# A change to a kernel

A Trainium2 kernel in raw Bass for eight cores. Each change is traced through the code before it is run; then its result is given, and at the end why.

## The inputs

From the reference program:

~~~python
kernel_name = 'mk_decoder_postln_d1_seqx_r4_a499a9'
~~~

The reference program's inputs, by name, type and shape, before any split over the cores:

~~~text
x: float32 [16, 256, 512]
ctx_2048: float32 [16, 256, 512]
L0_attn_Wqg: float32 [512, 3072]
L0_attn_Wkv: float32 [512, 3072]
L0_attn_Wo: float32 [2048, 512]
L0_attn_ls_iaw: float32 [16]
L0_attn_ls_hws: float32 [16]
L0_xattn_gamma: float32 []
L0_ffn_gate_up_packed: int32 [2816, 64]
L0_ffn_gate_up_scales: float16 [4, 2816]
L0_ffn_down_packed: int32 [512, 176]
L0_ffn_down_scales: float16 [11, 512]
~~~

## The kernel

This version passes the check below. Parts that the changes do not touch are left out, as marked.

~~~python
from contextlib import ExitStack
import numpy as np
import concourse.bass as bass
from concourse import mybir
P = 128
ALU = mybir.AluOpType
ACT = mybir.ActivationFunctionType
AXX = mybir.AxisListType.X
F32 = mybir.dt.float32
F16 = mybir.dt.float16
U16 = mybir.dt.uint16
I32 = mybir.dt.int32
BYTES = {F32: 4, F16: 2, U16: 2, I32: 4}
HI, LO = 0, 1
# ... lines 15 to 26 left out
class Memory:
    def __init__(self, nc, stack):
        self.nc, self.stack = nc, stack
# ... lines 30 to 33 left out
    def view(self, region, shape, dt=F32, at=0):
        count = int(np.prod(shape[1:]))
        flat = self.regions[region][:, at // 4:(at + count * BYTES[dt]) // 4]
        flat = flat if dt is F32 else flat.bitcast(dt)
        names = "abcdef"[:len(shape) - 1]
        if len(names) == 1:
            return flat
        return flat.rearrange(f"p ({' '.join(names)}) -> p {' '.join(names)}", **dict(zip(names, shape[1:])))
    def sb(self, name, shape, dt=F32):
        return self.stack.enter_context(self.nc.sbuf_tensor(name, shape, dt))
    def sem(self, name):
        return self.stack.enter_context(self.nc.semaphore(name))
def attention_phase(nc, mem, xs, ident, ident16, x, w_qg, w_kv, w_o, ls_iaw, ls_hws, fw):
# ... lines 47 to 49 left out
    DK = w_qg.shape[1] // H - DV
    TT = T // P
    KT = D // P
    HG = 4
    NG = H // HG
    HC = DK + DV
    QK, VC = 2 * HG * DK, HG * DV
# ... lines 57 to 67 left out
    STAGES, FIRST = 4, 8
# ... lines 69 to 128 left out
    s_xhi = sem("xT_high")
# ... lines 130 to 133 left out
    s_silu = sem("silu_done")
# ... lines 135 to 142 left out
    s_tqk = sem("qk_transposed")
    s_qkT = sem("qkT_ready")
    s_sim = sem("scores_ready")
    s_rel = sem("relu_done")
# ... lines 147 to 149 left out
    s_ags = sem("aggregate_squares")
    s_ass = sem("aggregate_sums")
    s_asm = sem("aggregate_sums_guarded")
    s_ari = sem("aggregate_rsqrt")
    s_ann = sem("aggregate_norm")
    s_ath = sem("aggregate_tanh")
    s_acr = sem("aggregate_scale_part")
    s_acc = sem("aggregate_scale")
# ... lines 158 to 162 left out
    s_oT = sem("oT_ready")
# ... lines 164 to 173 left out
    ORDER = ((0, 0), (0, 1), (1, 0), (1, 1), (2, 0), (3, 0), (2, 1), (3, 1))
    S = len(ORDER)
# ... lines 176 to 180 left out
    LAST_STEP = S - 1
# ... lines 182 to 190 left out
    SPLITS = [w_stages(0) + w_stages(1)[:BEFORE - FIRST], w_stages(1)[BEFORE - FIRST:6], w_stages(1)[6:] + wo_stages(0),
              w_stages(2)[:5], w_stages(2)[5:] + wo_stages(1), w_stages(3), wo_stages(2), wo_stages(3)]
    assert len(SPLITS[0]) == BEFORE
    ALL_STAGES = [x for part in SPLITS for x in part]
# ... lines 195 to 199 left out
    def stage_pieces(kind, i, kt, m, n):
# ... lines 201 to 204 left out
        at = [m * HG * DK, 2 * HG * DK + (1 - m) * VC]
        return [
            (heads[:, :, 0:DK], [w[i % 2][:, c, kt, at[0]:at[0] + HG * DK].rearrange("p (h c) -> p h c", h=HG)
                                 for c in (HI, LO)]),
            (heads[:, :, DK:HC], [w[i % 2][:, c, kt, at[1]:at[1] + VC].rearrange("p (h c) -> p h c", h=HG)
                                  for c in (HI, LO)]),
        ]
    def sync(sp, asides):
        def load_x(b):
            sp.dma_start(xs[:, b], x[b].rearrange("(t p) d -> p t d", p=P)).then_inc(s_xin[b], 16)
        def load_weights(first, last):
            for n, (kind, i, kt, m) in list(enumerate(ALL_STAGES))[first:last]:
                if n >= FIRST:
                    sp.wait_ge(s_wlo, n - (FIRST if n < FIRST + STAGES else STAGES) + 1)
# ... lines 219 to 223 left out
                sp.dma_start(dst, src).then_inc(s_stage[slot_of(n)], 16)
# ... lines 225 to 227 left out
        sp.dma_start(ls[:, 0:H], ls_iaw.rearrange("(a h) -> a h", a=1)).then_inc(s_ls, 16)
        sp.dma_start(ls[:, H:2 * H], ls_hws.rearrange("(a h) -> a h", a=1)).then_inc(s_ls, 16)
        load_weights(4, FIRST)
        load_x(1)
        fw.load_scales(sp)
        at = FIRST
        for s, aside in enumerate(asides):
            last = min(sum(len(part) for part in SPLITS[:s + 1]) + STAGES - 1, len(ALL_STAGES))
            load_weights(at, last)
            aside()
            at = last
        load_weights(at, len(ALL_STAGES))
    def tensor(pe):
        def transpose_x(b, t):
            for kt in range(KT):
                ins = nc.tensor.transpose(x_bank.get((b, t), tr)[:, kt * P:(kt + 1) * P],
# ... lines 244 to 260 left out
        def project(s, kind, t):
# ... lines 262 to 266 left out
            elif kind == 0:
                pe.wait_ge(s_silu, TT * (s - 1) + t + 1)
# ... lines 269 to 280 left out
        def transpose_qk(s, t, out):
# ... lines 282 to 284 left out
            elif out:
                pe.wait_ge(s_oT, TT * (s - 1))
# ... lines 287 to 294 left out
            ins.then_inc(s_tqk, 1)
        def scores(a, pair):
            if pair == 0:
                pe.wait_ge(s_qkT, TT * a + 2)
            if a == LAST_STEP and pair == 1:
                pe.wait_ge(s_silu, TT * S)
            else:
                after(pe, s_rel, 4 * a + 2 * pair)
# ... lines 303 to 310 left out
        def aggregate(a, pair):
# ... lines 312 to 314 left out
            if not (a == LAST_STEP and pair == 1):
                after(pe, s_ags, 2 * a + pair)
# ... lines 317 to 324 left out
        def transpose_o(u, t, attend, bank_used):
# ... lines 326 to 329 left out
            if t == 1:
                pe.wait_ge(s_oT, TT * u + 1)
            elif attend:
                pe.wait_ge(s_qkT, TT * (u + 2))
            else:
                pe.wait_ge(s_oT, TT * u)
# ... lines 336 to 341 left out
        def project_out(u, gap):
            k, b = ORDER[u]
            begins = u == 0 or ENDS[u - 1]
            pe.wait_ge(s_oT, TT * u + 2)
# ... lines 346 to 358 left out
        def second():
# ... lines 360 to 365 left out
            scores(0, 0)
            project(1, 2, 0)
            scores(0, 1)
# ... lines 369 to 374 left out
        def step(s, gap=no_gap, bank_used=None):
# ... lines 376 to 382 left out
            scores(a, 0)
            gap(0)
            project(s, 0, 1)
            scores(a, 1)
# ... lines 387 to 391 left out
            if s == LAST_STEP:
# ... lines 393 to 401 left out
        def tail(gap):
            a, u = S - 1, S - 2
            scores(a, 0)
            scores(a, 1)
            gap(0)
            aggregate(a, 0)
            transpose_o(u, 0, True, None)
            gap(1)
            aggregate(a, 1)
            transpose_o(u, 1, True, None)
            gap(2)
            project_out(u, gap)
            gap(3)
            transpose_o(a, 0, False, None)
            gap(4)
            transpose_o(a, 1, False, None)
            gap(5)
            project_out(a, lambda n: gap(n + PROJECTING))
            gap(6)
# ... lines 421 to 435 left out
        return step, tail
    def scalar(act):
        def split_weights(s, parts, of=4):
            for n, (kind, i, kt, m) in stages_of(s, parts, of):
                act.wait_ge(s_stage[slot_of(n)], 16 * slot_loads(n))
                for src, dst in stage_pieces(kind, i, kt, m, n):
                    ins = nc.scalar.activation(dst[HI], src, ACT.Copy, scale=WS)
                ins.then_inc(s_whi, 1)
        def chunk(s, kind, t):
# ... lines 445 to 447 left out
            if s > 0 or kind == 0:
                after(act, s_nat, 4 * s + j - 1 if s > 1 or kind == 1 else 4 * (s - 1) + j + 1)
                nc.scalar.activation(raw[:, t, :], bank[:], ACT.Copy).then_inc(s_raw, 1)
            if s == 1 and kind == 0:
                act.wait_ge(s_ssq, 2 + t + 1)
            elif kind == 0:
# ... lines 454 to 457 left out
        def gates(s, t):
            act.wait_ge(s_pp, 6 * s + 4 + t + 1)
            after(act, s_om, 2 * (s - 1))
            g = gate[:, s % 2, t, :]
            bank = (first[2] if s == 0 else pp)[t]
            nc.scalar.activation(g, bank[:], ACT.Silu, scale=1.0 / WS).then_inc(s_silu, 1)
            act.wait_ge(s_silu, TT * s + t + 1)
            nc.scalar.activation(g, g, ACT.Tanh).then_inc(s_gate, 1)
        def attention(a, pair, gap=no_gap):
            act.wait_ge(s_sim, 2 * a + pair + 1)
            for e in range(2):
                h = HG * ORDER[a][0] + 2 * pair + e
                nc.scalar.activation(att[:, pair, e, :], score_banks(a, pair)[e][:], ACT.Relu, bias=bias[:, h:h + 1],
                                     scale=AS / (WS * WS)).then_inc(s_rel, 1)
            gap(0)
            for e in range(2):
                act.wait_ge(s_rel, 4 * a + 2 * pair + e + 1)
                nc.scalar.activation(att[:, pair, e, :], att[:, pair, e, :], ACT.Square).then_inc(s_asq, 1)
        def aggregate_out(a, pair, proj):
            act.wait_ge(s_pv, 2 * a + pair + 1)
            after(act, s_o, 2 * (a - 1) + pair + 1)
            bank = value_bank(a, pair)
            nc.scalar.activation(agg[:, pair, :, :], bank[:].rearrange("p t e d -> p t (e d)"),
                                 ACT.Copy).then_inc(s_agc, 1)
            if proj:
                act.wait_ge(s_ssq, 4 * (a + 1) + 2 + pair + 1)
            else:
                after(act, s_ass, 2 * (a - 1) + pair + 1)
            nc.scalar.activation(sq[:, pair, :], bank[:].rearrange("p t e d -> p (t e d)"),
                                 ACT.Square).then_inc(s_ags, 1)
        def aggregate_tanh(a, pair):
            act.wait_ge(s_ann, 2 * a + pair + 1)
            nc.scalar.activation(ath[:, pair, :, :], ann[:, pair, :, :], ACT.Tanh,
                                 scale=1.0 / AGS).then_inc(s_ath, 1)
        def x_high(b, t):
            act.wait_ge(s_xtr, TT * b + t + 1)
            nc.scalar.activation(xT[HI][:, :, b * T + t * P:b * T + (t + 1) * P],
                                 x_bank.get((b, t), tr)[:].rearrange("p (k t) -> p k t", k=KT),
                                 ACT.Copy).then_inc(s_xhi, 1)
        def step(s, gap=no_gap):
            a, u = s - 1, s - 2
            if s == 0:
                x_high(1, 0)
                chunk(0, 0, 0)
                chunk(0, 0, 1)
                x_high(1, 1)
                chunk(0, 1, 0)
                chunk(0, 1, 1)
                gates(0, 0)
                chunk(1, 0, 0)
                chunk(1, 0, 1)
                gates(0, 1)
# ... lines 510 to 512 left out
            if s == 1:
# ... lines 514 to 518 left out
                gates(1, 0)
                split_weights(1, [0])
                aggregate_out(0, 0, True)
                gates(1, 1)
                split_weights(1, [1])
                aggregate_out(0, 1, True)
                aggregate_tanh(0, 0)
                split_weights(1, [2])
                return
            if s > 2:
                aggregate_tanh(u, 1)
            chunk(s, 0, 0)
            if s == 2:
                attention(a, 0, lambda n: aggregate_tanh(u, 1))
# ... lines 533 to 535 left out
            gap(0)
            chunk(s, 0, 1)
            attention(a, 1)
            split_weights(s, [0])
            chunk(s, 1, 0)
# ... lines 541 to 563 stand in the diff
        split_weights(-1, range(2, 4), BEFORE)
        act.wait_ge(s_lsb, 1)
        nc.scalar.activation(els[:], lsb, ACT.Exp).then_inc(s_els, 1)
        split_weights(-1, range(4, BEFORE), BEFORE)
        act.wait_ge(s_cch, 4)
        return step, tail
    def gpsimd(pool):
# ... lines 571 to 600 left out
        def step(s):
# ... lines 602 to 606 left out
            if a >= 0:
                aggregate_rsqrt(a, 0)
                scale_gate(a, 0)
                if s == LAST_STEP:
                    row_rsqrt(0)
# ... lines 612 to 619 stand in the diff
            scale_gate(a, 1)
            gap(1)
            row_rsqrt(1)
        return step, tail
    def vector(dve):
        def split_weights(s, parts, of=4):
            for n, (kind, i, kt, m) in stages_of(s, parts, of):
                dve.wait_ge(s_whi, n + 1)
                for src, dst in stage_pieces(kind, i, kt, m, n):
                    ins = nc.vector.scalar_tensor_tensor(out=dst[LO], in0=src, scalar=WS, in1=dst[HI],
                                                         op0=ALU.mult, op1=ALU.subtract)
                ins.then_inc(s_wlo, 1)
        def x_low(b, t):
            dve.wait_ge(s_xhi, TT * b + t + 1)
            nc.vector.tensor_tensor(xT[LO][:, :, b * T + t * P:b * T + (t + 1) * P],
                                    x_bank.get((b, t), tr)[:].rearrange("p (k t) -> p k t", k=KT),
                                    xT[HI][:, :, b * T + t * P:b * T + (t + 1) * P], ALU.subtract).then_inc(s_xT, 1)
        def copy_qkT(a, t):
            dve.wait_ge(s_tqk, TT * a + t + 1)
            nc.vector.tensor_copy(qkT[:].rearrange("p a c t -> p (a c) t")[:, :, t * P:(t + 1) * P],
                                  tr16.rearrange("p (j t) -> p j t", t=P)).then_inc(s_qkT, 1)
        def copy_oT(u, t):
            dve.wait_ge(s_tro, TT * u + t + 1)
            nc.vector.tensor_copy(oT[:].rearrange("p a h t -> p (a h) t")[:, :, t * P:(t + 1) * P],
                                  tr16.rearrange("p (j t) -> p j t", t=P)).then_inc(s_oT, 1)
        def sum_squares(s, j):
            heads = 2 * HG if j < 2 else HG
            dve.wait_ge(s_sq, 4 * s + j + 1)
            nc.vector.tensor_reduce(ssq[:, j, 0:heads], sq[:, j % 2, :].rearrange("p (h c) -> p h c", h=heads),
                                    AXX, ALU.add).then_inc(s_ssq, 1)
            dve.wait_ge(s_ssq, 4 * s + j + 1)
            nc.vector.tensor_scalar(ssq[:, j, 0:heads], ssq[:, j, 0:heads], (EPS * WS) ** 2, None,
                                    ALU.max).then_inc(s_ssm, 1)
        def norm(s, j):
            heads, t = (2 * HG if j < 2 else HG), j % 2
            dve.wait_ge(s_rno, 4 * s + j + 1)
            rows = raw[:, t, :]
            scale = rno[:, j, 0:heads].unsqueeze(2).broadcast_to([P, heads, 512 // heads])
            if j >= 2:
                rows = first[1][t][:] if s == 0 else rows
                nc.vector.tensor_tensor(v_n[:, s % 2, t, :].rearrange("p (h c) -> p h c", h=heads),
                                        rows.rearrange("p (h c) -> p h c", h=heads), scale, ALU.mult).then_inc(s_nat, 1)
                return
            nc.vector.tensor_tensor(rows.rearrange("p (h c) -> p h c", h=heads),
                                    rows.rearrange("p (h c) -> p h c", h=heads), scale, ALU.mult).then_inc(s_nrm, 1)
            dve.wait_ge(s_nrm, 2 * s + j + 1)
            nc.vector.tensor_copy(qk_n[:, t, HI, :], rows).then_inc(s_nhi, 1)
            dve.wait_ge(s_nhi, 2 * s + j + 1)
            nc.vector.tensor_tensor(qk_n[:, t, LO, :], rows, qk_n[:, t, HI, :], ALU.subtract).then_inc(s_nat, 1)
        def aggregate_sums(a, pair):
            dve.wait_ge(s_ags, 2 * a + pair + 1)
            nc.vector.tensor_reduce(ass[:, pair].rearrange("p t e -> p (t e)"),
                                    sq[:, pair, :].rearrange("p (j d) -> p j d", d=DV), AXX,
                                    ALU.add).then_inc(s_ass, 1)
            dve.wait_ge(s_ass, 2 * a + pair + 1)
            nc.vector.tensor_scalar(ass[:, pair], ass[:, pair], (EPS * AGS) ** 2, None,
                                    ALU.max).then_inc(s_asm, 1)
        def aggregate_norm(a, pair):
            dve.wait_ge(s_ari, 2 * a + pair + 1)
            nc.vector.tensor_tensor(ann[:, pair], ass[:, pair], ari[:, pair], ALU.mult).then_inc(s_ann, 1)
        def aggregate_scale(a, pair):
            dve.wait_ge(s_ath, 2 * a + pair + 1)
            nc.vector.tensor_tensor(acr[:, pair], ath[:, pair], ari[:, pair], ALU.mult).then_inc(s_acr, 1)
            h = HG * ORDER[a][0] + 2 * pair
            dve.wait_ge(s_acr, 2 * a + pair + 1)
            nc.vector.tensor_tensor(acc[:, pair], acr[:, pair],
                                    ehw[:, h:h + 2].unsqueeze(1).broadcast_to([P, TT, 2]),
                                    ALU.mult).then_inc(s_acc, 1)
        def output(a, pair):
            cols = slice(pair * 2 * DV, (pair + 1) * 2 * DV)
            dve.wait_ge(s_cg, 2 * a + pair + 1)
            dve.wait_ge(s_agc, 2 * a + pair + 1)
            nc.vector.tensor_tensor(agg[:, pair], agg[:, pair], gate[:, a % 2, :, cols], ALU.mult).then_inc(s_om, 1)
            dve.wait_ge(s_om, 2 * a + pair + 1)
            nc.vector.tensor_copy(o_n[:, :, HI, cols], agg[:, pair]).then_inc(s_ohi, 1)
            dve.wait_ge(s_ohi, 2 * a + pair + 1)
            nc.vector.tensor_tensor(o_n[:, :, LO, cols], agg[:, pair], o_n[:, :, HI, cols],
                                    ALU.subtract).then_inc(s_o, 1)
        def residual(u):
            b = ORDER[u][1]
            dve.wait_ge(s_y, RESIDUALS[u] + 1)
            after(dve, s_z, TT * RESIDUALS[u])
            for t in range(TT):
                nc.vector.scalar_tensor_tensor(out=xs[:, b, t, :], in0=y[t][:], scalar=1.0 / (WS * WS),
                                               in1=xs[:, b, t, :], op0=ALU.mult, op1=ALU.add).then_inc(s_z, 1)
        def row_variance(b):
            for t in range(TT):
                dve.wait_ge(s_z, TT * RESIDUALS[LAST[b]] + t + 1)
                nc.vector.bn_stats(st6[:, t, :], xs[:, b, t, :]).then_inc(s_st, 1)
            dve.wait_ge(s_st, TT * (b + 1))
            nc.vector.memset(held[:], 0.0)
            for t in range(TT):
                nc.vector.bn_aggr(mv[:, t, :], st6[:, t, :]).then_inc(s_mv, 1)
            for t in range(TT):
                dve.wait_ge(s_mv, TT * b + t + 1)
                nc.vector.tensor_scalar(vre[:, t:t + 1], mv[:, t, 1:2], LN_EPS, None, ALU.add).then_inc(s_vre, 1)
        def layernorm(b):
            dve.wait_ge(s_rst, b + 1)
            for t in range(TT):
                nc.vector.tensor_scalar(xs[:, b, t, :], xs[:, b, t, :], mv[:, t, 0:1], rst[:, t:t + 1],
                                        ALU.subtract, ALU.mult).then_inc(s_x1, 1)
        def step(s, gap=no_gap):
            a, u = s - 1, s - 2
            proj, attend, out = s < S, 0 <= a < S, u >= 0
            if s == 0:
                x_low(1, 0)
                sum_squares(0, 0)
                sum_squares(0, 1)
                x_low(1, 1)
                norm(0, 0)
                norm(0, 1)
                sum_squares(0, 2)
                sum_squares(0, 3)
                copy_qkT(0, 0)
                sum_squares(1, 0)
                norm(0, 2)
                norm(0, 3)
                sum_squares(1, 1)
                norm(1, 0)
                copy_qkT(0, 1)
                norm(1, 1)
                return
            if s == 1:
                sum_squares(1, 2)
                split_weights(0, [0, 1])
                sum_squares(1, 3)
                copy_qkT(1, 0)
                norm(1, 2)
                split_weights(0, [2, 3])
                norm(1, 3)
                split_weights(1, [0])
                aggregate_sums(0, 0)
                copy_qkT(1, 1)
                split_weights(1, [1])
                aggregate_norm(0, 0)
                aggregate_scale(0, 0)
                split_weights(1, [2])
                aggregate_sums(0, 1)
                output(0, 0)
                return
            if out:
                aggregate_norm(u, 1)
                aggregate_scale(u, 1)
# ... lines 763 to 768 stand in the diff
            if out:
                copy_oT(u, 0)
            gap(2)
            norm(s, 1)
            sum_squares(s, 2)
# ... lines 774 to 776 left out
            if out:
                copy_oT(u, 1)
            gap(3)
            norm(s, 2)
            sum_squares(s, 3)
            split_weights(s, [1])
            aggregate_sums(a, 0)
            norm(s, 3)
            aggregate_norm(a, 0)
# ... lines 786 to 799 stand in the diff
            split_weights(s, [3])
# ... lines 801 to 827 stand in the diff
            gap(6)
            copy_oT(a, 1)
            gap(7)
            residual(a)
            row_variance(1)
            gap(8)
            layernorm(1)
# ... lines 835 to 846 left out
        nc.vector.tensor_scalar(c_qk[:, :, 0, :], r_in[:].rearrange("p (g h) -> p g h", g=NG), WS, None,
                                ALU.mult).then_inc(s_cch, 1)
        dve.wait_ge(s_cch, 4)
        split_weights(-1, range(6, BEFORE), BEFORE)
        return step, tail
    phase = Phase(sync, tensor, scalar, gpsimd, vector)
    phase.S, phase.TT, phase.z_all = S, TT, TT * RESIDUALS[S]
    phase.s_silu, phase.s_rel, phase.s_ags, phase.s_oT = s_silu, s_rel, s_ags, s_oT
    phase.s_z, phase.s_x1, phase.s_wlo, phase.stages = s_z, s_x1, s_wlo, len(ALL_STAGES)
    return phase
class FfnWeights:
    VS = 2.0 ** -14
    XS = 64.0
    HS = 1.0 / 64
    DS = 1.0 / (HS * VS)
    GROUPS = 2
    VALUE, SCALE, HIGH, LOW = range(4)
    def __init__(self, nc, mem, ident16, gate_up_packed, gate_up_scales, down_packed, down_scales):
        KT, HALF, words = gate_up_packed.shape
        J, _, down_words = down_packed.shape
        I, D = 2 * words, 4 * down_words
# ... lines 868 to 871 left out
        self.KT, self.J, self.I, self.D = KT, J, I, D
# ... lines 873 to 877 left out
        self.gu_sc = mem.view("scores", [P, 2 * J * P], F16)[0:KT]
        self.dn_scale = mem.view("wo", [P, J, D], F16)
        self.w_gu = mem.view("w0", [P, 2, KT, I], F16)
        self.w_dn = mem.view("w1", [P, 2, J, D], F16)
# ... lines 882 to 897 left out
    def load_scales(self, sp):
        sp.dma_start(self.gu_sc, self.gate_up_scales).then_inc(self.s_sld, 16)
    def load_gate_up(self, sp):
        for half in range(2):
            sp.dma_start(self.gu_pk[half * P // 2:(half + 1) * P // 2], self.gate_up_packed.rearrange("g b c -> b g c")
                         ).then_inc(self.s_gpk, 16)
    def load_down(self, sp):
        for half in range(2):
            sp.dma_start(self.dn_pk[half * P // 2:(half + 1) * P // 2], self.down_packed.rearrange("j b c -> b j c")
                         ).then_inc(self.s_dpk, 16)
        sp.dma_start(self.dn_scale, self.down_scales.rearrange("(a j) o -> a j o", a=1).broadcast_to([P, self.J, self.D])
                     ).then_inc(self.s_dsc, 16)
    def transpose_scales(self, pe, bank):
        pe.wait_ge(self.s_sld, 16)
        KT, J = self.KT, self.J
        bank16 = bank[:].bitcast(F16)
# ... lines 914 to 917 left out
    def copy_scales(self, act, bank):
        act.wait_ge(self.s_str, 1)
        bank16 = bank[:].bitcast(F16)
        scales = bank16[:, 0:2 * self.J * self.KT].rearrange("p (h j g) -> p h j g", h=2, g=self.KT)
        for h in range(2):
            ins = self.nc.scalar.activation(self.gu_scale[:, h, :, :], scales[:, h, :, :], ACT.Copy,
# ... lines 924 to 931 left out
    def digits(self, chunk):
# ... lines 933 to 936 left out
        value = self.w_dn[:, HI, a:b, :]
        rows = value.rearrange("p j (e c) -> p j e c", e=2)
        return value.rearrange("p j o -> p (j o)"), [(e, self.dn_words[:, a:b, :], rows[:, :, e, :]) for e in range(2)]
    def decode(self, eng, chunk, stage):
# ... lines 941 to 960 left out
        elif stage == self.SCALE:
# ... lines 962 to 969 left out
        elif stage == self.HIGH:
            eng.wait_ge(self.s_prod, t + 1)
            nc.scalar.activation(value, self.dn_prod[:, t % 2, 0:size], ACT.Copy).then_inc(self.s_dhi, 1)
        else:
            _, a, b = self.CHUNKS[chunk]
            eng.wait_ge(self.s_dhi, t + 1)
            nc.gpsimd.tensor_tensor(self.w_dn[:, LO, a:b, :].rearrange("p j o -> p (j o)"),
                                    self.dn_prod[:, t % 2, 0:size], value, ALU.subtract).then_inc(self.s_dlo, 1)
def cross_phase(nc, mem, xs, ident, fw, before, ctx_in, gamma):
    UNITS, _, L = ctx_in.shape
    DQ = 32
    HU = P // DQ
    LT = L // P
# ... lines 983 to 986 left out
    SLOTS = HU * LT
# ... lines 988 to 992 left out
    PAIR = 2 * LT
    TT = xs.shape[2]
    assert L == 512 and UNITS == 4
# ... lines 996 to 998 left out
        return mem.sem("c_" + name)
    def sems(name, count=2):
        return [sem(f"{name}{u}") for u in range(count)]
    def loaded(sems, u):
# ... lines 1003 to 1009 stand in the diff
    wide = mem.view("x_parts", [P, LT, HU, DQ], at=2048)
    wide_flat = mem.view("x_parts", [P, LT, P], at=2048)
    stk_x = [mem.view("raw", [P, HU, L], F16), mem.view("qk", [P, HU, L], F16),
             mem.view("gate", [P, HU, L], F16), mem.view("gate", [P, HU, L], F16, at=4096)]
    stk_c = mem.view("stacks", [P, UNITS, HU, L], F16)
    X_ROWS, C_ROWS = (HI, HI, LO), (HI, LO, HI)
    STACKED = 16 * len(X_ROWS) * HU
    vT = sb("vT", [P, UNITS, LT - LTS, HU, P])
    vT_hi = sb("vT_hi", [P, UNITS, LTS, HU, P], F16)
    vT_lo = sb("vT_lo", [P, UNITS, LTS, HU, DQ], F16)
    w_hi = mem.view("v", [P, W_RING, L], F16)
    w_lo = mem.view("v", [P, W_RING, L], F16, at=4096)
    wgt = mem.view("scores", [P, 2, LT, L])
    mx = sb("mx", [P, 2, SLOTS])
    m16 = sb("m16", [SLOTS, 2, P], F16)
# ... lines 1025 to 1038 left out
    s_stkc, s_stkx = sems("ctx_stacked", UNITS), sems("x_stacked", UNITS)
    s_mrow = sems("maxima_row_loaded")
    s_chi, s_clo = sem("ctx_high"), sem("ctx_parts_ready")
    s_xhi, s_xlo = sem("x_high"), sem("x_parts_ready")
# ... lines 1043 to 1055 left out
    END_AT = dict(copy0=5, copy1=11, pick=13, invert=13, widen=14, spread=15, attention=17, residual=18,
                  stats=19, moments=20, guard=20, rsqrt=20, norm=23)
    def ending(s, i, what):
        u, at = divmod(SLOTS * (s - 2) + i - END_AT[what], SLOTS)
        return u if at == 0 and has(u) else None
    def x_unit(u):
        return xs[:, u // TT, u % TT, :]
# ... lines 1063 to 1069 left out
    for chunk, first in enumerate(CHUNKS_AT, EARLY_CHUNKS):
        for stage in range(fw.SCALE if chunk < fw.GU_CHUNKS else fw.LOW + 1):
            plan = DECODE_AT[ENGINE.get(stage, ON_VECTOR)]
            plan.setdefault(first + STAGE_AT[stage], []).append((chunk, stage))
    def decode_at(engine, eng, s, i):
        for chunk, stage in DECODE_AT[engine].get(SLOTS * s + i, ()):
            fw.decode(eng, chunk, stage)
    def sync(sp):
        def load_gamma():
            sp.dma_start(gam[:], gamma.rearrange("(p c) -> p c", c=1).broadcast_to([P, 1])).then_inc(s_gam, 16)
        def load_ctx(u):
            if u >= 2:
                sp.wait_ge(s_clo, u - 1)
                sp.wait_ge(s_ctr, u - 1)
            sp.dma_start(cx[:, u % 2, :], ctx_in[u]).then_inc(s_cin[u % 2], 16)
        def stack(u, parts, ready, stk, rows, stacked):
            sp.wait_ge(ready, u + 1)
            for g, part in enumerate(rows):
                for h in range(HU):
                    sp.dma_start(stk[g * DQ:(g + 1) * DQ, h, :],
                                 parts[h * DQ:(h + 1) * DQ, u % 2, part, :]).then_inc(stacked[u], 16)
# ... lines 1091 to 1097 stand in the diff
                         m16[:, u % 2, :]).then_inc(s_mrow[u % 2], 16)
        return load_gamma, load_ctx, stack_ctx, stack_x, maxima_row
    def tensor(pe):
        def transpose_ctx(u):
            pe.wait_ge(*loaded(s_cin, u))
            for lt in range(LT):
                at = slice(lt * P, (lt + 1) * P)
                ins = nc.tensor.transpose(tr[:, at], cx[:, u % 2, at], ident[:])
            ins.then_inc(s_ctr, 1)
        def scores(u, j):
            h, qt = divmod(j, LT)
            if j == 0:
                pe.wait_ge(s_stkc[u], STACKED)
                pe.wait_ge(s_stkx[u], STACKED)
                if u == 0:
                    pe.wait_ge(before.s_rel, 4 * before.S)
            after(pe, s_mx, SLOTS * u + j - 1)
            nc.tensor.matmul(score[j % 2][:], stk_x[u][0:KS, h, qt * P:(qt + 1) * P], stk_c[0:KS, u, h, :],
                             start=True, stop=True).then_inc(s_sc, 1)
        def transpose_maxima(u):
            pe.wait_ge(s_mx, SLOTS * (u + 1))
            pe.wait_ge(before.s_oT, before.TT * before.S)
            after(pe, s_m16, u)
            nc.tensor.transpose(tr[0:SLOTS, 0:P], mx[:, u % 2, :], ident[:]).then_inc(s_mtr, 1)
        def scores_T(u, j):
            h, lt = divmod(j, LT)
            if j == 0:
                pe.wait_ge(*loaded(s_mrow, u))
                if u == 0:
                    pe.wait_ge(s_cst, 2)
                    pe.wait_ge(before.s_ags, 2 * before.S)
            after(pe, s_exp, SLOTS * u + j - 1)
            nc.tensor.matmul(scoreT[j % 2][:], stk_c[0:KS + 1, u, h, lt * P:(lt + 1) * P],
                             stk_x[u][0:KS + 1, h, :], start=True, stop=True).then_inc(s_scT, 1)
        def weigh(u, j):
            h, lt = divmod(j, LT)
            first, last = j % PAIR == 0, j % PAIR == PAIR - 1
            if j == 0:
                pe.wait_ge(s_vlo, u + 1)
                if u == 0:
                    pe.wait_ge(before.s_z, before.z_all)
# ... lines 1139 to 1149 left out
            else:
                pe.wait_ge(s_exp, SLOTS * u + j + 1)
                ins = nc.tensor.matmul(bank[:], vT[:, u, lt - LTS, h, :], wgt[:, h % 2, lt, :], start=first, stop=last)
                ins.then_inc(s_pv if last else s_wd, 1)
        def step(s, slots):
            for i in slots:
                if has(s):
                    scores(s, i)
# ... lines 1158 to 1165 left out
                if u is not None:
# ... lines 1167 to 1170 left out
                    if u == 0:
                        pe.wait_ge(before.s_ags, 2 * before.S)
# ... lines 1173 to 1184 left out
    def scalar(act):
        def ctx_high(u):
            act.wait_ge(*loaded(s_cin, u))
            if u >= 2:
                act.wait_ge(s_stkc[u - 2], STACKED)
            nc.scalar.activation(c_parts[:, u % 2, HI, :], cx[:, u % 2, :], ACT.Copy).then_inc(s_chi, 1)
        def x_high(u):
# ... lines 1192 to 1198 stand in the diff
                act.wait_ge(s_cst, 2)
            for h in range(HU):
                at = slice(h * DQ, (h + 1) * DQ)
                nc.scalar.activation(vT_hi[:, u, :, h, at], tiles[:, 0:LTS, h, :], ACT.Copy)
                ins = nc.scalar.activation(vT[:, u, :, h, at], tiles[:, LTS:, h, :], ACT.Copy)
# ... lines 1204 to 1216 left out
        def step(s, slots):
            for i in slots:
# ... lines 1219 to 1221 left out
                if i == 2 and has(s - 1):
# ... lines 1223 to 1226 left out
                    nc.scalar.activation(m16[:, u % 2, :], tr[0:SLOTS, 0:P], ACT.Copy).then_inc(s_m16, 1)
                if SLOTS * s + i in X_AT:
                    x_high(UNITS - TT + X_AT.index(SLOTS * s + i))
                for pair in range(2):
                    u = ending(s, i, f"copy{pair}")
                    if u is not None:
# ... lines 1233 to 1237 left out
                        nc.scalar.activation(val[mine, :], pv[pair][mine, :], ACT.Copy)
                        nc.scalar.activation(wsum[others, :], pv[pair][others, :], ACT.Copy).then_inc(s_vc, 1)
                u = ending(s, i, "widen")
                if u is not None:
                    act.wait_ge(s_ri, u + 1)
                    after(act, s_inv, u)
                    if u == 0:
                        act.wait_ge(s_stkx[UNITS - 1], STACKED)
                    nc.scalar.activation(wide, inverse[:].unsqueeze(3).broadcast_to([P, LT, HU, DQ]),
                                         ACT.Copy).then_inc(s_wide, 1)
                decode_at(ON_SCALAR, act, s, i)
        return ctx_high, x_high, copy_values, step
    def gpsimd(pool):
# ... lines 1251 to 1264 left out
            nc.gpsimd.affine_select(out=pick[:], in_=pick[:], compare_op=ALU.not_equal, fill=1.0, base=base,
                                    pattern=[[-DQ, HU]], channel_multiplier=1).then_inc(s_pk, 1)
        def ctx_low(u):
            pool.wait_ge(s_chi, u + 1)
            nc.gpsimd.tensor_tensor(c_parts[:, u % 2, LO, :], cx[:, u % 2, :], c_parts[:, u % 2, HI, :],
# ... lines 1270 to 1276 stand in the diff
            n = h * LTS + lt
            pool.wait_ge(s_exp, SLOTS * u + j + 1)
            if u >= ROUNDED_BY_VECTOR:
                pool.wait_ge(s_whi, HU * LTS * (u - ROUNDED_BY_VECTOR) + n + 1)
            nc.gpsimd.tensor_tensor(w_lo[:, n % W_RING, :], wgt[:, h % 2, lt, :], w_hi[:, n % W_RING, :],
# ... lines 1282 to 1295 left out
    def vector(dve):
# ... lines 1297 to 1312 left out
        def end_unit(f, what):
            x = x_unit(f)
# ... lines 1315 to 1318 left out
            elif what == "attention":
                dve.wait_ge(s_inv, f + 1)
                nc.vector.tensor_tensor(attn[:], val[:], inv[:], ALU.mult).then_inc(s_on, 1)
            elif what == "residual":
# ... lines 1323 to 1327 left out
            elif what == "stats":
                dve.wait_ge(s_z, f + 1)
                nc.vector.bn_stats(st6[:], x).then_inc(s_st, 1)
            elif what == "moments":
# ... lines 1332 to 1334 left out
            elif what == "guard":
                dve.wait_ge(s_mv, f + 1)
                nc.vector.tensor_scalar(vre[:], mv[:, 1:2], LN_EPS, None, ALU.add).then_inc(s_vre, 1)
            elif what == "norm":
# ... lines 1339 to 1352 left out
    phase = Phase(sync, tensor, scalar, gpsimd, vector)
    phase.SLOTS, phase.UNITS = SLOTS, UNITS
    phase.EXPS_END = SLOTS * (UNITS + 1) + T_AT
    phase.ALL = SLOTS * (UNITS + 1) + END_AT["norm"] + 1
    phase.s_vlo, phase.s_mx, phase.s_exp, phase.s_vc, phase.s_on = s_vlo, s_mx, s_exp, s_vc, s_on
    phase.s_m16, phase.s_x2 = s_m16, s_x2
    return phase
def ffn_phase(nc, mem, xs, ident, fw, before, out):
    B, TT_B, D = xs.shape[1:]
    TT = B * TT_B
# ... lines 1363 to 1371 left out
    def small(shape):
        at = small_at[0]
        small_at[0] += 4 * int(np.prod(shape[1:]))
        return mem.view("w0", shape, at=at)
    def sem(name):
        return mem.sem("f_" + name)
    xT = mem.view("ctx", [P, 2, KT, TT * P], F16)
    part = [mem.view("wo", [P, 2, 2, TB], at=2 * J * D), mem.view("stage", [P, 2, 2, TB], at=2 * 4 * fw.CHUNK)]
    GU = 4
    gu = mem.view("stacks", [P, GU, 2, TB])
    hid = mem.view("out", [P, 2, TB], at=J * D)
    kept = [mem.view(region, [P, 2, TB], F16, at=2 * 2 * TB * i) for region in ("raw", "qk", "out_t") for i in range(4)]
# ... lines 1384 to 1393 left out
    WIDE = PAIRS * [at >= before.EXPS_END for at in TILE_SLOTS].index(True)
# ... lines 1395 to 1398 left out
    s_xtr, s_xhi, s_xlo = sem("x2_transposed"), sem("xT_high"), sem("xT_ready")
# ... lines 1400 to 1419 left out
    def unit_at(g):
        return [u for u, at in enumerate(TRANSPOSE_AT) if at == g]
    def sync(sp):
        for t in range(TT):
            sp.wait_ge(s_out, t + 1)
            sp.dma_start(out.rearrange("(t p) d -> t p d", p=P)[t], z[:, t, :]).then_inc(s_sto, 16)
        sp.wait_ge(s_sto, 16 * TT)
    def tensor(pe):
        def transpose_x(u):
            pe.wait_ge(before.s_x2, u + 1)
            if u == 0:
                pe.wait_ge(before.s_m16, before.UNITS)
            after(pe, s_xlo, u)
# ... lines 1433 to 1436 left out
        def group_sums(n, p):
            b, j = divmod(n, J)
            h, m = p // 2, PAIRS * n + p
            if n == 0 and p == 0:
                pe.wait_ge(fw.s_val, fw.GU_CHUNKS)
                pe.wait_ge(before.s_mx, before.SLOTS * before.UNITS)
            if j == 0 and p == 0:
                pe.wait_ge(s_xlo, TT_B * (b + 1))
            bank = z_bank(m)
            if m == WIDE + 2:
                pe.wait_ge(before.s_exp, before.SLOTS * before.UNITS)
            elif m == BLOCK + 2:
                pe.wait_ge(before.s_on, before.UNITS)
            elif m == BLOCK + 3:
                pe.wait_ge(s_xlo, TT)
# ... lines 1452 to 1469 left out
        def slot(g):
# ... lines 1471 to 1477 left out
            if g == DOWN_SLOTS[0]:
                pe.wait_ge(fw.s_val, len(fw.CHUNKS))
                pe.wait_ge(fw.s_dlo, fw.DN_CHUNKS)
                pe.wait_ge(before.s_vc, 2 * before.UNITS)
            for n, t in DOWN_IN_SLOTS.get(g, ()):
# ... lines 1483 to 1492 left out
    def scalar(act):
        def x_high(u):
            act.wait_ge(s_xtr, u + 1)
            nc.scalar.activation(xT[:, HI, :, u * P:(u + 1) * P], tr[:].rearrange("p (k t) -> p k t", k=KT), ACT.Copy,
                                 scale=XS).then_inc(s_xhi, 1)
        def scale_even(n, p):
# ... lines 1499 to 1502 left out
            nc.scalar.activation(part[n % 2][:, h, p % 2, :], z_bank(m)[:, 0:TB], ACT.Copy,
# ... lines 1504 to 1511 left out
        def hidden_high(n):
# ... lines 1513 to 1515 left out
            nc.scalar.activation(kept[n % KEPT][:, HI, :], hid[:, n % 2, :], ACT.Copy).then_inc(s_hhi, 1)
        def slot(g):
            for u in unit_at(g):
                x_high(u)
# ... lines 1520 to 1589 left out
    def vector(dve):
        def x_low(u):
            dve.wait_ge(s_xhi, u + 1)
            nc.vector.scalar_tensor_tensor(out=xT[:, LO, :, u * P:(u + 1) * P],
                                           in0=tr[:].rearrange("p (k t) -> p k t", k=KT), scalar=XS,
                                           in1=xT[:, HI, :, u * P:(u + 1) * P], op0=ALU.mult,
                                           op1=ALU.subtract).then_inc(s_xlo, 1)
# ... lines 1597 to 1609 left out
        def hidden_low(n):
            dve.wait_ge(s_hhi, n + 1)
            nc.vector.tensor_tensor(kept[n % KEPT][:, LO, :], hid[:, n % 2, :], kept[n % KEPT][:, HI, :],
                                    ALU.subtract).then_inc(s_hlo, 1)
        def residual(t):
            dve.wait_ge(s_rinv, t + 1)
            nc.vector.scalar_tensor_tensor(out=z[:, t, :], in0=yb[t][:], scalar=rinv[:, t:t + 1],
                                           in1=xs[:, t // TT_B, t % TT_B, :], op0=ALU.mult, op1=ALU.add).then_inc(s_res, 1)
            dve.wait_ge(s_res, t + 1)
            nc.vector.bn_stats(st6[:, t, :], z[:, t, :]).then_inc(s_st, 1)
            dve.wait_ge(s_st, t + 1)
            nc.vector.memset(held[:], 0.0)
            nc.vector.bn_aggr(mv[:, t, :], st6[:, t, :]).then_inc(s_mv, 1)
            dve.wait_ge(s_mv, t + 1)
            nc.vector.tensor_scalar(vre[:, t:t + 1], mv[:, t, 1:2], LN_EPS, None, ALU.add).then_inc(s_vre, 1)
        def layernorm(t):
            dve.wait_ge(s_rst, t + 1)
            nc.vector.tensor_scalar(z[:, t, :], z[:, t, :], mv[:, t, 0:1], rst[:, t:t + 1], ALU.subtract,
                                    ALU.mult).then_inc(s_out, 1)
# ... lines 1629 to 1642 left out
        def main():
            for i in range(J + 2):
# ... lines 1645 to 1652 left out
                for t in range(TT_B):
                    if i == FIRST_ENDS + 2 * t + 1:
                        residual(t)
                    if i == FIRST_ENDS + 2 * t + 2:
                        layernorm(t)
            for t in range(TT_B, TT + 1):
                if t < TT:
                    residual(t)
                if t > TT_B:
                    layernorm(t - 1)
        return slot, main
# ... lines 1664 to 1670 stand in the diff
TILE_SLOTS = [75, 78, 81, 84, 87, 90, 93, 95, 97, 99, 102]
ADD_LAGS, PRODUCT_LAG, BEND_LAG, HIDDEN_LAG, SPLIT_LAG = (1, 2), 2, 4, 5, 6
DOWN_SLOTS = [94, 96, 99, 100, 102, 103, 104, 105]
# ... lines 1674 to 1681 stand in the diff
                  down_scales, out):
    B, T, D = x.shape
    TT = T // P
    UNITS = B * TT
    with ExitStack() as stack:
        mem = Memory(nc, stack)
        xs = mem.sb("xs", [P, B, TT, D])
        ident, ident16 = mem.sb("ident", [P, P]), mem.sb("ident16", [P, P], F16)
# ... lines 1690 to 1693 left out
        block = stack.enter_context(nc.Block())
        S = attention.S
        def at_gap(n, work):
            return lambda m: work() if m == n else None
        def slots_at(plan, step):
            def gap(n):
                for i in range(*plan.get(n, (0, 0))):
                    step(i // cross.SLOTS, [i % cross.SLOTS])
            return gap
        def chunks_at(eng, plan):
            def gap(n):
                for chunk, stage in plan.get(n, ()):
                    fw.decode(eng, chunk, stage)
            return gap
# ... lines 1708 to 1712 left out
        def _(sp):
            load_gamma, load_ctx, stack_ctx, stack_x, maxima_row = cross.sync(sp)
            asides = [lambda: (load_ctx(0), load_ctx(1)), load_gamma, lambda: stack_ctx(0),
                      lambda: (load_ctx(2), stack_ctx(1)), lambda: load_ctx(3), lambda: stack_ctx(2), lambda: stack_ctx(3)]
            attention.sync(sp, asides)
            sp.wait_ge(attention.s_wlo, attention.stages)
            fw.load_gate_up(sp)
# ... lines 1720 to 1725 left out
            sp.wait_ge(attention.s_x1, UNITS)
            fw.load_down(sp)
            for u in range(2, UNITS):
                maxima_row(u)
            ffn.sync(sp)
        @block.tensor
        def _(pe):
            attend, attend_last = attention.tensor(pe)
            transpose_ctx, step = cross.tensor(pe)
            for s in range(S):
                u = s - CTX_AT
                if 0 <= u < UNITS:
                    attend(s, at_gap(0, lambda: transpose_ctx(u)), (cross.s_vlo, u + 1))
                else:
                    attend(s)
            attend_last(slots_at(TAIL_TENSOR, step))
# ... lines 1742 to 1744 left out
        @block.scalar
        def _(act):
            attend, attend_last = attention.scalar(act)
            ctx_high, x_high, copy_values, step = cross.scalar(act)
            for s in range(S):
# ... lines 1750 to 1760 stand in the diff
        @block.gpsimd
        def _(pool):
            attend, attend_last = attention.gpsimd(pool)
            ctx_low, x_low, step = cross.gpsimd(pool)
            for s in range(S):
                attend(s)
                if s in SPLIT_AT:
                    ctx_low(SPLIT_AT.index(s))
            attend_last(at_gap(0, lambda: (x_low(0), x_low(1))))
# ... lines 1770 to 1773 left out
        def _(dve):
            fw.make_shifts()
            attend, attend_last = attention.vector(dve)
            values_low, step = cross.vector(dve)
            for s in range(S):
                u = s - CTX_AT
# ... lines 1780 to 1786 stand in the diff
            main()
NCORES = 8
def build_program(nc, x_shape, weights):
    x, ctx, out = (nc.dram_tensor(name, x_shape, F32, kind=kind).ap() for name, kind in
                   (("in_x", "ExternalInput"), ("in_ctx", "ExternalInput"), ("out", "ExternalOutput")))
# ... lines 1792 to 1828 left out
~~~

## The check

Each version is built for the chip and then run in the instruction-level simulator with its race detector on. The run must end, and the outputs must be finite and agree with the reference within bounds. A version can fail by a data race, a semaphore race, a deadlock, NaN or inf, wrong values, a read of memory that it has not written, or a refusal by the build. The simulator fills memory that was never written with NaN and refuses most reads of bytes that still belong to an earlier tile. The race detector takes semaphore waits and drains, with what follows from them, as order. Queue order serves between TensorE's matmuls and transposes, except in the row-tile case below; on another engine it does not order a compute instruction's write after an earlier compute instruction's read, whatever the distance. It also counts as data races, when nothing orders them, two engines on one PSUM bank and 32-partition quadrant, reads included; two matmuls from different row tiles of one tiling mode into one bank and quadrant; and two Pool instructions in which different Q7 cores both read or both write the same 16 partitions, the cores being counted from each operand's start partition. A wait on an engine's compute instruction covers its earlier compute instructions. Most reads of SBUF or PSUM bytes last written under another tensor's name are refused, padding included.

## Change 1, to the kernel above

~~~diff
--- before.py
+++ after.py
@@ -541,23 +541,27 @@
             split_weights(s, [1])
             chunk(s, 1, 1)
             aggregate_out(a, 0, True)
+            if s == LAST_STEP:
+                aggregate_tanh(a, 0)
+                gates(s, 0)
+                aggregate_out(a, 1, True)
+                gap(1)
+                gates(s, 1)
+                return
             gates(s, 0)
             split_weights(s, [2])
             aggregate_tanh(a, 0)
             aggregate_out(a, 1, True)
             split_weights(s, [3])
             gates(s, 1)
-        def tail(gap):
+        def tail():
             a, u = S - 1, S - 2
             attention(a, 0, lambda n: aggregate_tanh(u, 1))
             attention(a, 1)
-            gap(0)
             aggregate_out(a, 0, False)
             aggregate_out(a, 1, False)
-            gap(1)
             aggregate_tanh(a, 0)
             aggregate_tanh(a, 1)
-            gap(2)
         split_weights(-1, range(2), BEFORE)
         x_high(0, 0)
         x_high(0, 1)
@@ -612,8 +616,8 @@
                 aggregate_rsqrt(a, 1)
         def tail(gap):
             a, u = S - 1, S - 2
+            gap(0)
             scale_gate(u, 1)
-            gap(0)
             aggregate_rsqrt(a, 0)
             aggregate_rsqrt(a, 1)
             scale_gate(a, 0)
@@ -763,6 +767,9 @@
             sum_squares(s, 0)
             if out:
                 output(u, 1)
+            if s == LAST_STEP:
+                last(gap)
+                return
             norm(s, 0)
             gap(1)
             sum_squares(s, 1)
@@ -786,14 +793,6 @@
             aggregate_scale(a, 0)
             gap(4)
             split_weights(s, [2])
-            if s == LAST_STEP:
-                residual(u)
-                row_variance(0)
-                copy_qkT(s, 0)
-                aggregate_sums(a, 1)
-                copy_qkT(s, 1)
-                gap(5)
-                return
             output(a, 0)
             copy_qkT(s, 0)
             aggregate_sums(a, 1)
@@ -801,27 +800,49 @@
             if out and ENDS[u]:
                 residual(u)
             copy_qkT(s, 1)
+        def last(gap):
+            s, a, u = S - 1, S - 2, S - 3
+            sum_squares(s, 1)
+            norm(s, 0)
+            copy_oT(u, 0)
+            norm(s, 1)
+            copy_oT(u, 1)
+            sum_squares(s, 2)
+            gap(1)
+            aggregate_sums(a, 0)
+            norm(s, 2)
+            sum_squares(s, 3)
+            aggregate_norm(a, 0)
+            aggregate_scale(a, 0)
+            norm(s, 3)
+            gap(2)
+            residual(u)
+            row_variance(0)
+            output(a, 0)
+            layernorm(0)
+            copy_qkT(s, 0)
+            aggregate_sums(a, 1)
+            gap(3)
+            copy_qkT(s, 1)
+            aggregate_norm(a, 1)
         def tail(gap):
             a, u = S - 1, S - 2
-            aggregate_norm(u, 1)
-            output(u, 0)
             aggregate_scale(u, 1)
-            layernorm(0)
+            gap(0)
             output(u, 1)
             copy_oT(u, 0)
             copy_oT(u, 1)
-            gap(0)
+            gap(1)
             aggregate_sums(a, 0)
-            gap(1)
             aggregate_sums(a, 1)
-            for pair in range(2):
-                aggregate_norm(a, pair)
             gap(2)
-            for pair in range(2):
-                aggregate_scale(a, pair)
+            aggregate_norm(a, 0)
+            aggregate_norm(a, 1)
             gap(3)
+            aggregate_scale(a, 0)
+            aggregate_scale(a, 1)
+            gap(4)
             output(a, 0)
-            gap(4)
             output(a, 1)
             gap(5)
             copy_oT(a, 0)
@@ -1003,7 +1024,7 @@
         return sems[u % 2], 16 * (u // 2 + 1)
     cx = mem.view("ctx", [P, 2, L])
     c_parts = mem.view("ctx", [P, 2, 2, L], F16, at=4096)
-    x_parts = mem.view("x_parts", [P, 2, 2, L], F16)
+    x_parts = [mem.view("scores", [P, 2, 2, L], F16, at=12288)] * 2 + [mem.view("x_parts", [P, 2, 2, L], F16)] * 2
     val = mem.view("x_parts", [P, L], at=4096)
     wsum = mem.view("x_parts", [P, L], at=6144)
     attn = mem.view("x_parts", [P, L])
@@ -1091,7 +1112,7 @@
         def stack_ctx(u):
             stack(u, c_parts, s_clo, stk_c[:, u], C_ROWS, s_stkc)
         def stack_x(u):
-            stack(u, x_parts, s_xlo, stk_x[u], X_ROWS, s_stkx)
+            stack(u, x_parts[u], s_xlo, stk_x[u], X_ROWS, s_stkx)
         def maxima_row(u):
             sp.wait_ge(s_m16, u + 1)
             sp.dma_start(stk_x[u][KS:KS + 1, :, :].rearrange("o h (a q) -> o (h a) q", q=P),
@@ -1192,7 +1213,7 @@
             act.wait_ge(before.s_x1, u + 1)
             if u >= 2:
                 act.wait_ge(s_stkx[u - 2], STACKED)
-            nc.scalar.activation(x_parts[:, u % 2, HI, :], x_unit(u), ACT.Copy).then_inc(s_xhi, 1)
+            nc.scalar.activation(x_parts[u][:, u % 2, HI, :], x_unit(u), ACT.Copy).then_inc(s_xhi, 1)
         def copy_values(u):
             act.wait_ge(s_ctr, u + 1)
             if u == 0:
@@ -1270,7 +1291,7 @@
                                     ALU.subtract).then_inc(s_clo, 1)
         def x_low(u):
             pool.wait_ge(s_xhi, u + 1)
-            nc.gpsimd.tensor_tensor(x_parts[:, u % 2, LO, :], x_unit(u), x_parts[:, u % 2, HI, :],
+            nc.gpsimd.tensor_tensor(x_parts[u][:, u % 2, LO, :], x_unit(u), x_parts[u][:, u % 2, HI, :],
                                     ALU.subtract).then_inc(s_xlo, 1)
         def weights_low(u, j):
             h, lt = divmod(j, LT)
@@ -1664,7 +1685,7 @@
     phase = Phase(sync, tensor, scalar, gpsimd, vector)
     phase.LAST_SLOT = max(TRANSPOSE_AT + DOWN_SLOTS + [TILE_SLOTS[-1] + SPLIT_LAG])
     return phase
-DECODE_VECTOR = {7: {1: [(0, 0)], 2: [(1, 0)], 3: [(2, 0)]}}
+EARLY_VECTOR = {1: [(0, 0)], 2: [(1, 0)], 3: [(2, 0)]}
 EARLY_CHUNKS = 3
 CHUNKS_AT = [25, 31, 32, 39, 41, 46, 55, 58, 63, 68, 72]
 STAGE_AT = [0, 1, 3, 5]
@@ -1674,8 +1695,8 @@
 TRANSPOSE_AT = [70, 73, 89, 105]
 X_AT = [27, 28]
 TAIL_SLOTS = 24
-TAIL_TENSOR = {2: (0, 2), 12: (2, 4), 14: (4, 6), 16: (6, 8), 3: (8, 12), 4: (12, 14), 5: (14, 16), 22: (16, 18), 24: (18, 20), 26: (20, 22), 6: (22, 24)}
-TAIL_VECTOR = {1: (0, 2), 2: (2, 6), 3: (6, 8), 4: (8, 10), 5: (10, 12), 6: (12, 16), 7: (16, 20), 8: (20, 24)}
+TAIL_TENSOR = {1: (0, 2), 2: (2, 4), 12: (4, 6), 14: (6, 8), 16: (8, 10), 3: (10, 12), 4: (12, 14), 5: (14, 16), 22: (16, 18), 24: (18, 20), 26: (20, 22), 6: (22, 24)}
+TAIL_VECTOR = {1: (0, 4), 2: (4, 6), 3: (6, 8), 4: (8, 10), 5: (10, 12), 6: (12, 14), 7: (14, 18), 8: (18, 24)}
 SPLIT_AT = [1, 2, 3, 4]
 CTX_AT = 2
 def decoder_layer(nc, x, ctx, w_qg, w_kv, w_o, ls_iaw, ls_hws, gamma, gate_up_packed, gate_up_scales, down_packed,
@@ -1750,11 +1771,13 @@
                 u = s - CTX_AT
                 if 0 <= u < UNITS:
                     attend(s, at_gap(0, lambda: copy_values(u)))
+                elif s == S - 1:
+                    attend(s, at_gap(1, lambda: (x_high(0), x_high(1))))
                 else:
                     attend(s)
                 if s in SPLIT_AT:
                     ctx_high(SPLIT_AT.index(s))
-            attend_last(at_gap(0, lambda: (x_high(0), x_high(1))))
+            attend_last()
             slot, main = ffn.scalar(act)
             steps_from(0, step, slot)
             main()
@@ -1780,7 +1803,7 @@
                 if 0 <= u < UNITS:
                     attend(s, at_gap(1, lambda: values_low(u)))
                 else:
-                    attend(s, chunks_at(dve, DECODE_VECTOR.get(s, {})))
+                    attend(s, chunks_at(dve, EARLY_VECTOR if s == S - 1 else {}))
             attend_last(slots_at(TAIL_VECTOR, step))
             slot, main = ffn.vector(dve)
             steps_from(TAIL_SLOTS, step, slot)
~~~

### Trace

1. Hunks in order.
- Scalar last step: a branch at `s == LAST_STEP` with `gap(1)` before `gates(s, 1)`; tail loses its gaps.
- Pool tail: `gap(0)` moves above `scale_gate(u, 1)`.
- DVE step: a new `last(gap)`; the old last-step block goes.
- DVE tail: `aggregate_norm(u, 1)`, `output(u, 0)`, `layernorm(0)` leave; gaps renumbered 0 to 8.
- `x_parts`: units 0 and 1 move to "scores" at 12288; three users are indexed by `u`.
- `EARLY_VECTOR` replaces `DECODE_VECTOR`.
- `TAIL_TENSOR` and `TAIL_VECTOR` get new ranges; scalar runs `x_high(0)`, `x_high(1)` inside step 7.

2. Does scalar's earlier `x_high(0)` block something it needs? `act.wait_ge(before.s_x1, u + 1)` wants 1, then 2. `last` issues `residual(5)`, `row_variance(0)`, `output(6, 0)`, `layernorm(0)`, two increments. Before them scalar must supply `aggregate_out(6, 0)` and `aggregate_tanh(6, 0)`, both issued ahead of `gap(1)`, as is `aggregate_out(6, 1)`. `aggregate_out(6, 1, True)` waits for `s_ssq` 4*7+2+1+1 = 32, from `sum_squares(7, 3)`, ahead of `residual`. `layernorm(0)` waits for `s_rst`, from Pool's `row_rsqrt(0)` after `scale_gate(6, 0)`, whose `acc` comes from the earlier `aggregate_scale(6, 0)`. The printed part has no cycle; the middle of PE step 7 is left out.

3. Are the units of `last` right? It sets `s, a, u = S - 1, S - 2, S - 3` = 7, 6, 5, equal to step's `a = s - 1`, `u = s - 2`. Outputs run (5,1), (6,0), (6,1), (7,0), (7,1). `aggregate_out(7, 0)` waits for `s_o` 2*6+0+1 = 13, met by `output(6, 0)`. Before `output(6, 0)` rewrites `o_n`, `copy_oT(5, 1)` waits for `s_tro` 12, so PE has finished reading it. `aggregate_norm(6, 1)` follows `aggregate_sums(6, 1)`, and the tail starts with `aggregate_scale(6, 1)`. Sound. The dropped `split_weights(7, ...)` calls have no part: SPLITS has eight entries, and `split_weights(-1, ...)` takes the first, so step 6 takes the last.

4. New place of `x_parts[0]`, `x_parts[1]`: 2*2*512*2 = 4096 bytes, scores bytes 12288 to 16383. `wgt` is 2*4*512*4 = 16384 bytes, so unit 0 shares bytes with `wgt[:, 1, 2]` and unit 1 with `wgt[:, 1, 3]`. Could unit 0's exponentials overwrite them while `stack_x` still reads? `scores_T(0, 0)` waits for the maxima row, hence for all of unit 0's scores, after `s_stkx[0]`. Unit 1: the maxima of unit 0 are handled in step 1 (`if i == 2 and has(s - 1)`), and PE step calls `scores(s, i)` first, so `scores(1, 0)` has waited for `s_stkx[1]`. The exponentials wait on PE behind it. `gu_sc` starts at 0 and spans 512*J bytes, well below 12288 with J = 11 as TILE_SLOTS suggests. Attention's own use of that region is left out.

5. Are `mv` and `rst` reused safely? `row_variance(1)` waits for `s_z`, after `s_y`, after PE's `scores(1, 0)`, after `s_stkx[1]`, after `x_high(1)`, which saw `s_x1` at 2. `layernorm(0)`'s reads are thereby finished.

6. `EARLY_VECTOR` decodes in gaps 1 to 3 of `last`. The target is w0; the last group, ORDER[7] = (3, 1), uses w1 by `w[i % 2]`. Closed as far as printed.

7. Tail interleaving. SLOTS = HU*LT = 4*4 = 16, so index 16 onward is unit 1. PE slot k waits by `after(pe, s_mx, SLOTS * u + j - 1)` for k - 1 maxima. Taking one maximum per DVE slot (its body is left out), a DVE range ending at n leaves `s_mx` = n.
- PE gap 1: slots 0, 1 need nothing. DVE sits at `copy_oT(6, 1)`, whose transpose follows on PE.
- PE gap 2: slots 2, 3 need 1 and 2; DVE gap 1 covers slots 0 to 3, alternating with PE.
- PE gap 12: slots 4, 5 need 3, 4. PE gap 14: slots 6, 7 need 5, 6; DVE gap 2 ends at 6.
- PE gap 16: slots 8, 9 need 7, 8; DVE gap 3 ends at 8. It waits on Pool and scalar, which have already been supplied by `aggregate(7, 1)`.
- PE gap 3: slots 10, 11 need 9, 10; DVE gap 4 ends at 10.
- PE gap 4: 12, 13 need 11, 12; DVE gap 5 ends at 12, before `copy_oT(7, 0)`.
- PE gap 5: 14, 15 need 13, 14; DVE gap 6 ends at 14.
Clean so far.

8. The end: PE runs `project_out(a, lambda n: gap(n + PROJECTING))`, with 22: (16, 18), 24: (18, 20), 26: (20, 22). Slots 16, 17 need 15, 16; slots 18, 19 need 17, 18. DVE gap 7 is now (14, 18), so `s_mx` reaches 18. Gap 26: slot 20 waits for 19. The nineteenth maximum is slot 18, in DVE gap 8: (18, 24). Before gap 8 DVE runs `residual(a)`, with `dve.wait_ge(s_y, RESIDUALS[u] + 1)`, then `row_variance(1)`. Is `s_y` for unit 7 incremented before gap 26? It comes from `project_out(7)`, inside which gap 26 is called. The old plan had 7: (16, 20): 20 maxima before `residual`, exactly slot 21's need. The new one stops two short.

9. Could gap 26 lie after the final matmul of `project_out(7)`? Lines 346 to 358 are left out. The printed gap numbers there are 2, 4, 6 past a base, and `gap(6)` follows at once with its own range (22, 24); likewise 16 is followed at once by `gap(3)` with another range. Separate ranges there suggest that more matmuls follow number 6, as with eight groups (two row tiles by four heads). `residual` reads both `y[t]` on one count of `s_y`, so the increment belongs to the end. Then PE waits for `s_mx` 19 and DVE for `s_y`: a cycle. The Trainium skill's debugging page names an unsatisfiable set of semaphore waits as a usual cause of a kernel hang.

10. Weighing: the moved `x_parts` and `last` are ordered by printed waits. The one count that does not close is `s_mx` 19 at PE slot 20 against `s_y` at `residual(7)`. If gap 26 precedes the increment, the hang comes on every schedule. The unseen project_out loop leaves some room for a pass. The forecast is a deadlock in the attention tail.

Verdict before the run: it deadlocks (chance of passing: 30 in 100).

### Result

The version failed with a data race.

~~~text
RaceCondition: Single-core race (core 0)
WRITE(r_qk) without proper synchronization with prior op READ(r_qk) which is PE instruction #1272, but this WRITE is only synchronized with PE instructions through #1259. The current op is SDMA packets on HWDGE queue of SP (qSPDynamicHW) engines 0,1,2,3,4,5,6,7,8,9,10,11,12,13,14,15 (#122 on engine 0).
Prior Instruction I-1753 :  PE Matmult wait:S[a_qkT_ready]>=15 out=[dt.float16@bank7_set:[[1024, 128], [1, 128]]] in=[dt.float16@ident16_set:[[128, 128], [1, 128]], dt.float16@r_qk_set+1024:[[2048, 128], [1, 128]]] start_tensor_calc=True stop_tensor_calc=True is_transpose=True tile_size=(128, 128) tile_position=(0, 0) 
Current Instruction I-225 :  SP DMACopy out=[dt.float16@r_qk_set+1024:[[2048, 32], [1, 512]]] in=[dt.float16@r_scores_set+531456:[[8192, 32], [1, 512]]] queue=qSPDynamicHW mode=Copy oob_is_err=True cce_op=AluOpType.bypass single_packet=False ant_dge_precooked=False  update:S[c_x_stacked1]+=16
~~~

## Trying a fix

The SP write at `r_qk_set+1024` is `stack_x(1)` filling `stk_x[1]`, head 2. PE #1272 is a `transpose_qk(7, 1)` read of the same bytes, and SP is ordered only after PE #1259. The added `gap(1)` call of `x_high` in scalar step 7 took away one guard of the order, and the earlier `layernorm(0)` another: `x_high(1)` needs `s_x1` 2, which `layernorm(0)` now gives before `copy_qkT(7, 0)`. Formerly `attention(7, ...)` on scalar came first, behind all transposes. A repair must make SP wait for `s_tqk` at TT*S = 16. Only unit 1's stack needs it: `stk_x[0]` lies in "raw", whose last `norm` reads precede `layernorm(0)`, so `x_high` stays early. Step 8's count is mended too: `s_mx` stops at 18 before `residual(7)`, while PE gap 26 needs 20, likely before `s_y`.

~~~diff
--- before.py
+++ after.py
@@ -875,4 +875,5 @@
     phase.s_silu, phase.s_rel, phase.s_ags, phase.s_oT = s_silu, s_rel, s_ags, s_oT
     phase.s_z, phase.s_x1, phase.s_wlo, phase.stages = s_z, s_x1, s_wlo, len(ALL_STAGES)
+    phase.s_tqk = s_tqk
     return phase
 class FfnWeights:
@@ -1113,4 +1114,6 @@
             stack(u, c_parts, s_clo, stk_c[:, u], C_ROWS, s_stkc)
         def stack_x(u):
+            if u == 1:
+                sp.wait_ge(before.s_tqk, before.TT * before.S)
             stack(u, x_parts[u], s_xlo, stk_x[u], X_ROWS, s_stkx)
         def maxima_row(u):
@@ -1697,5 +1700,5 @@
 TAIL_SLOTS = 24
 TAIL_TENSOR = {1: (0, 2), 2: (2, 4), 12: (4, 6), 14: (6, 8), 16: (8, 10), 3: (10, 12), 4: (12, 14), 5: (14, 16), 22: (16, 18), 24: (18, 20), 26: (20, 22), 6: (22, 24)}
-TAIL_VECTOR = {1: (0, 4), 2: (4, 6), 3: (6, 8), 4: (8, 10), 5: (10, 12), 6: (12, 14), 7: (14, 18), 8: (18, 24)}
+TAIL_VECTOR = {1: (0, 4), 2: (4, 6), 3: (6, 8), 4: (8, 10), 5: (10, 12), 6: (12, 14), 7: (14, 20), 8: (20, 24)}
 SPLIT_AT = [1, 2, 3, 4]
 CTX_AT = 2
~~~

Count 16 of `s_tqk` covers both transposes of step 7, so every read of "qk" precedes the DMA writes. The transposes need nothing that SP issues later, so the wait closes no cycle. DVE slots 18 and 19 need only PE gap 24, which asks for 18 maxima. The remaining risk is attention's unseen use of "scores" and of the PSUM banks that the earlier slots 0 to 3 now touch. A pass is more likely than not. Chance of passing: 68 in 100.

The patched version passed the check.

The run confirms that the race is gone and that the patched version ends with right values; it was not run on a chip. The wait cures the fault and keeps `x_high(1)` early. It is not the only repair, as "must" in the try suggests: an SP wait for `s_qkT` at 16 would order the write too, since `copy_qkT(7, 1)` waits for the same transposes. It gives up the overlap of unit 1's stack copies with the last transposes, heads 0 and 1 included, whose bytes only the t = 0 transpose reads. The `TAIL_VECTOR` hunk rests on the place of the `s_y` increment in left-out lines, and no run tested it alone.

## Why change 1 failed

Engines run independently and only semaphores order them, as the Trainium skill's architecture page says, so SP must wait for the last reader of "qk".

At least two guards stood before the change. Besides scalar's queue, `layernorm(0)` stood in the tail after step 7's `copy_qkT(s, 1)`, which waits for `s_tqk` 16, so `s_x1` carried the order as well. Either one left in place would have kept it; the `gap(1)` call alone would not have removed it. On a chip the DMA could overwrite the digits before PE reads them; how often is not run.

The trace in hindsight. No step visited the destination of `stack_x`. Step 4 followed only the new source in "scores", and step 2 asked only whether the `s_x1` wait could hang, not what its later place had guarded. The assumption was that an earlier `s_x1` frees nothing else. The printed lines `mem.view("qk", [P, HU, L], F16)`, `layernorm(0)` followed by `copy_qkT(s, 0)`, and `dve.wait_ge(s_tqk, TT * a + t + 1)` would have shown that unit 1's stack could now precede the last transpose.

Steps 8 to 10 forecast a deadlock; the run stopped at the race, so that hang is neither shown nor ruled out. Taking one maximum per DVE slot, the counts hold: slot 20 needs `s_mx` 19 and DVE stood at 18 before `residual(7)`. The hang also needs gap 26 to precede the `s_y` increment. The patched version does not depend on that place, since its DVE gap 7 again ends at 20.

Step 10's "ordered by printed waits" was false for the path from `layernorm(0)` in `last` through `x_parts` to `stk_x[1]`. Step 3's "Sound" rested on the units and outputs of `last` and did not look at the place of `layernorm(0)` ahead of `copy_qkT(s, 0)`.

To carry over. When a change raises a semaphore earlier in an engine's program, list every buffer its waiters then overwrite, DMA destinations included, and check that some chain of waits, through that increment or another, still puts every earlier read and write of each before the overwrite.
